# Normalised selective scan with a routed top-two expert feed-forward layer

A Trainium2 kernel in raw Bass, and a series of changes to it. Each change is traced through the code, then its result is given.

The prologue normalises 32 token tiles, transposes them into xT as fp16 high and low parts, splits the projection weights the same way and prepares the routing. A scan phase runs once per batch row over 4 chunks of 512 tokens and 32 (half, state) steps: TensorE projects into PSUM banks, ScalarE takes exponentials, GpSimd forms products and VectorE runs the scan and the sums. The row 0 scan also splits the expert weights into wsplit and scatters tokens into xs; the expert phase runs 39 blocks of 256 slots and writes ys; the row 1 scan also gathers ys and stores the output. Within a phase the engines are ordered by hand-counted semaphores, many preset so that double-buffered halves start out free, and each phase is its own `nc.Block()`.

## The inputs

The reference program's inputs, by name, type and shape:

~~~text
L0_attn_x: float32 [2, 2048, 256]
L0_attn_A: float32 [256, 16]
L0_attn_W_delta: float32 [256, 256]
L0_attn_delta_bias: float32 [256]
L0_attn_W_B: float32 [4096, 256]
L0_attn_W_C: float32 [4096, 256]
L0_ffn_W1: float32 [8, 256, 1024]
L0_ffn_b1: float32 [8, 1024]
L0_ffn_W2: float32 [8, 1024, 256]
L0_ffn_b2: float32 [8, 256]
L0_ffn_Wr: float32 [256, 8]
L0_ffn_br: float32 [8]
~~~

## The kernel

This version passes the check below. Parts that the changes do not touch are left out, as marked.

~~~python
from contextlib import ExitStack
import concourse.bass as bass
import concourse.mybir as mybir
from concourse.alu_op_type import AluOpType as ALU
F32 = mybir.dt.float32
F16 = mybir.dt.float16
I32 = mybir.dt.int32
U32 = mybir.dt.uint32
ACT = mybir.ActivationFunctionType
AX = mybir.AxisListType
P = 128
B, L, D = 2, 2048, 256
T = B * L
N = 16
E = 8
F = 1024
KC = D // P
FC = F // P
NT = T // P
CH = 512
CT = CH // P
NCH = T // CH
RCH = L // CH
EPS = 1e-5
WSCALE = 64.0
BT = 256
BS = BT // P
NBLK = 2 * T // BT + E - 1
NSLOT = NBLK * BT
MAXB = T // BT
BIG = 3.0e38
TILES = KC * N
PIECE = 1024
NPIECE = 4
class Chain:
    def __init__(self, eng, sem):
        self.eng, self.sem, self.n = eng, sem, 0
    def run(self, ins):
        self.n += 1
        ins.then_inc(self.sem, 1)
        self.eng.wait_ge(self.sem, self.n)
def project_z(nc, keep, out, c, done):
    for hf in range(KC):
        k = 0
        for kc in range(KC):
            for a, b in ((0, 0), (0, 1), (1, 0)):
                k += 1
                ins = nc.tensor.matmul(out[hf][:], keep["Wd"][:, a, kc, hf * P:(hf + 1) * P],
                                       keep["xT"][:, bass.ds(c, 1), b, kc, :].squeeze(1),
                                       start=(k == 1), stop=(k == 3 * KC))
    ins.then_inc(done, 1)
def softplus_parts(nc, act, keep, src, z_ready, z_count, chain, chain_at, taken, ln_done):
    act.wait_ge(z_ready, z_count)
    for hf in range(KC):
        bias = keep["dbias"][:, hf:hf + 1]
        nc.scalar.activation(keep["zt"][:, hf], src[hf][:], ACT.Abs, scale=1.0 / WSCALE, bias=bias).then_inc(chain, 1)
        ins = nc.scalar.activation(keep["rel"][:, hf], src[hf][:], ACT.Relu, scale=1.0 / WSCALE, bias=bias)
        if taken is not None:
            ins.then_inc(taken, 1)
    act.wait_ge(chain, chain_at + KC)
    nc.scalar.activation(keep["zt"][:], keep["zt"][:], ACT.Exp, scale=-1.0).then_inc(chain, 1)
    act.wait_ge(chain, chain_at + (KC + 1))
    nc.scalar.activation(keep["zt"][:], keep["zt"][:], ACT.Ln, bias=1.0).then_inc(ln_done, 1)
def prologue(nc, io, keep, banks, ctx):
    def sb(name, shape, dt):
        return ctx.enter_context(nc.sbuf_tensor(name, shape, dt))
    def sem(name):
        return ctx.enter_context(nc.semaphore(name))
    GN = 2
    GW = GN * D
    NG = N // GN
# ... lines 72 to 83 left out
    va = sb("va", [P, NT], F32)
    vb = sb("vb", [P, NT], F32)
    ident = keep["ident"]
    ones = sb("ones", [P, P], F16)
    tri = sb("tri", [P, P], F16)
    rev = sb("rev", [P, E], F32)
    thr = sb("thr", [P, MAXB], F32)
    blk = sb("blk", [P, NBLK], F32)
    one_r = sb("one_r", [P, NT * E], F32)
    wscale = sb("wscale", [P, 1], F32)
    zero = keep["yall"][:, NCH - 1, 0, 0:D]
    rel, zt, dcur = keep["rel"], keep["zt"], keep["dcur"]
    small_in = sem("small_in")
    wgrp_in = [sem("wgrp_in0"), sem("wgrp_in1")]
    XP = 4
    x_in = [sem(f"x_in{k}") for k in range(XP)]
    consts = sem("consts")
    zero_set = sem("zero_set")
    b_hi = sem("b_hi")
    b_lo = sem("b_lo")
    c_hi = sem("c_hi")
    c_lo = sem("c_lo")
    wd_hi = sem("wd_hi")
# ... lines 107 to 128 left out
    WB = keep["WB"][:].rearrange("p h c n d -> p h c (n d)")
    WC = keep["WC"][:].rearrange("p h c n d -> p h c (n d)")
    xT = keep["xT"]
    def router_sb(name):
        return sb(name, [P, NT, E], F32)
# ... lines 134 to 136 left out
    M = sb("M", [P, E, NT], F32)
# ... lines 138 to 151 left out
    def _(sp):
        for k in range(XP):
            tiles = slice(k * NT // XP, (k + 1) * NT // XP)
            sp.dma_start(xall[:, tiles, :], io["x_tok"][:, tiles, :]).then_inc(x_in[k], 16)
        sp.dma_start(stWd[:], io["WdT"].rearrange("(c p) m -> p c m", p=P)).then_inc(small_in, 16)
        sp.dma_start(stWr[:], io["Wr"].rearrange("(c p) m -> p c m", p=P)).then_inc(small_in, 16)
        sp.dma_start(brb[:], io["br"].partition_broadcast(P)).then_inc(small_in, 16)
        sp.dma_start(keep["A"][:], io["A"].rearrange("(h p) n -> p h n", p=P)).then_inc(small_in, 16)
        sp.dma_start(keep["dbias"][:], io["dbias"]).then_inc(small_in, 16)
        with sp.Fori(0, NG // 2) as i:
            for par in range(2):
                sp.wait_ge(b_lo, i * 2 + (par + 1))
                sp.wait_ge(c_lo, i * 2 + (par + 1))
                at = i * (2 * GW) + par * GW
                sp.dma_start(stB[:, par], wb_v[:, :, bass.ds(at, GW)]).then_inc(wgrp_in[par], 16)
                sp.dma_start(stC[:, par], wc_v[:, :, bass.ds(at, GW)]).then_inc(wgrp_in[par], 16)
        sp.wait_ge(zero_set, 1)
        sp.dma_start(io["xs"].rearrange("(p r) d -> p r d", p=P),
                     zero.unsqueeze(1).broadcast_to([P, NSLOT // P, D])).then_inc(keep["zeros_out"], 16)
    @block.gpsimd
    def _(pool):
        pool.sem_inc(c_lo, 2)
        nc.gpsimd.memset(zero, 0.0).then_inc(zero_set, 1)
        nc.gpsimd.memset(ident[:], 0.0)
        nc.gpsimd.memset(tri[:], 1.0)
        nc.gpsimd.memset(ones[:], 1.0)
        nc.gpsimd.memset(wscale[:], WSCALE)
        nc.gpsimd.memset(one_r[:], 1.0).then_inc(consts, 1)
        pool.wait_ge(consts, 1)
        nc.gpsimd.affine_select(out=ident[:], in_=ident[:], compare_op=ALU.not_equal, fill=1.0, base=0,
                                pattern=[[-1, P]], channel_multiplier=1)
        nc.gpsimd.affine_select(out=tri[:], in_=tri[:], compare_op=ALU.is_gt, fill=0.0, base=0,
                                pattern=[[1, P]], channel_multiplier=-1)
        nc.gpsimd.iota(rev[:], pattern=[[-1, E]], base=E, channel_multiplier=0,
                       allow_small_or_imprecise_dtypes=True)
        nc.gpsimd.iota(thr[:], pattern=[[BT, MAXB]], base=0, channel_multiplier=0,
                       allow_small_or_imprecise_dtypes=True)
        nc.gpsimd.iota(blk[:], pattern=[[1, NBLK]], base=0, channel_multiplier=0,
                       allow_small_or_imprecise_dtypes=True).then_inc(consts, 1)
        with pool.Fori(0, NG // 2) as i:
            for par in range(2):
                pool.wait_ge(c_hi, i * 2 + (par + 1))
                nc.gpsimd.tensor_tensor(stC[:, par], stC[:, par],
                                        wscale[:].unsqueeze(2).broadcast_to(list(stC[:, par].shape)),
                                        ALU.mult).then_inc(c_scaled, 1)
                pool.wait_ge(c_scaled, i * 2 + (par + 1))
                at = i * (2 * GW) + par * GW
                nc.gpsimd.tensor_tensor(WC[:, 1, :, bass.ds(at, GW)], stC[:, par], WC[:, 0, :, bass.ds(at, GW)],
                                        ALU.subtract).then_inc(c_lo, 1)
        pool.wait_ge(ln_ready, 1)
        nc.gpsimd.tensor_tensor(dcur[:, 0], rel[:, 0], zt[:, 0], ALU.add).then_inc(delta_ready, 1)
        pool.wait_ge(delta_ready, 1)
    @block.scalar
    def _(act):
        act.wait_ge(small_in, 80)
        nc.scalar.activation(stWd[:], stWd[:], ACT.Copy, scale=WSCALE).then_inc(act_chain, 1)
        nc.scalar.activation(stWr[:], stWr[:], ACT.Copy, scale=WSCALE).then_inc(act_chain, 1)
        act.wait_ge(act_chain, 2)
        nc.scalar.activation(Wd[:, 0], stWd[:], ACT.Copy).then_inc(wd_hi, 1)
        nc.scalar.activation(Wr[:, 0], stWr[:], ACT.Copy).then_inc(wd_hi, 1)
        act.wait_ge(var_ready, 1)
        nc.scalar.activation(va[:], vb[:], ACT.Sqrt).then_inc(std_ready, 1)
        def weight_group(i, par):
            at = i * (2 * GW) + par * GW
            act.wait_ge(wgrp_in[par], i * 32 + 32)
            nc.scalar.activation(WB[:, 0, :, bass.ds(at, GW)], stB[:, par], ACT.Copy, scale=WSCALE).then_inc(b_hi, 1)
            nc.scalar.activation(WC[:, 0, :, bass.ds(at, GW)], stC[:, par], ACT.Copy, scale=WSCALE).then_inc(c_hi, 1)
        with act.Fori(0, NCH // 2) as i:
            for par in range(2):
                weight_group(i, par)
                for kc in range(KC):
                    act.wait_ge(xt_ready, i * (2 * KC) + ((par + 2) * KC + kc + 1))
                    nc.scalar.activation(xt_at(0, kc, i, par), banks[par * KC + kc][:], ACT.Copy).then_inc(xt_hi, 1)
        softplus_parts(nc, act, keep, banks[4:6], z_ready, 1, z_chain, 0, None, ln_ready)
        act.wait_ge(gap_ready, 1)
        nc.scalar.activation(keep["w"][:, 1, :], keep["w"][:, 0, :], ACT.Exp).then_inc(gap_exp, 1)
    @block.vector
    def _(dve):
        v = nc.vector
        dve.sem_inc(xn_kept, 2)
        dve.sem_inc(b_lo, 2)
        dve.sem_inc(xt_lo, 2 * KC)
        for k in range(XP):
            dve.wait_ge(x_in[k], 16)
            with dve.Fori(k * NT // XP // 4, (k + 1) * NT // XP // 4) as i:
                for q in range(4):
                    one = bass.ds(i * 4 + q, 1)
                    v.bn_stats(stats[:, one, :].rearrange("p a b -> p (a b)"),
                               xall[:, one, :].rearrange("p a b -> p (a b)")).then_inc(stat_chain, 1)
        ch = Chain(dve, stat_chain)
        ch.n = NT
# ... lines 243 to 262 left out
        with dve.Fori(0, NCH // 2) as i:
            for par in range(2):
                dve.wait_ge(xn_kept, i * 2 + (par + 1))
                dve.wait_ge(xt_ready, i * (2 * KC) + KC * (par + 1))
                for q in range(CT):
                    t = i * (2 * CT) + (par * CT + q)
                    ins = v.tensor_scalar(xcur[:, par, q, :], xall[:, bass.ds(t, 1), :].rearrange("p a b -> p (a b)"),
                                          mean[:, bass.ds(t, 1)], rstd[:, bass.ds(t, 1)],
                                          ALU.subtract, ALU.mult)
                ins.then_inc(xn_ready, 1)
                dve.wait_ge(xn_ready, i * 2 + (par + 1))
                v.tensor_scalar(xall[:, bass.ds(i * (2 * CT) + par * CT, CT), :], xcur[:, par], 1.0, None,
                                ALU.mult).then_inc(xn_kept, 1)
            for par in range(2):
                at = i * (2 * GW) + par * GW
                dve.wait_ge(b_hi, i * 2 + (par + 1))
                v.scalar_tensor_tensor(WB[:, 1, :, bass.ds(at, GW)], stB[:, par], WSCALE, WB[:, 0, :, bass.ds(at, GW)],
                                       ALU.mult, ALU.subtract).then_inc(b_lo, 1)
                for kc in range(KC):
                    dve.wait_ge(xt_hi, i * (2 * KC) + (par * KC + kc + 1))
                    v.tensor_tensor(xt_at(1, kc, i, par), banks[par * KC + kc][:], xt_at(0, kc, i, par),
                                    ALU.subtract).then_inc(xt_lo, 1)
        dve.wait_ge(sc_ready, NCH)
        dve.wait_ge(consts, 2)
        def per_token(ap):
            return ap.unsqueeze(2).broadcast_to([P, NT, E])
        def per_expert(ap):
            return ap.unsqueeze(1).broadcast_to([P, NT, E])
# ... lines 291 to 334 left out
    def _(pe):
        mm = nc.tensor.matmul
        pe.sem_inc(xt_ready, 2 * KC)
        pe.wait_ge(consts, 2)
        pe.wait_ge(wd_lo, 2)
        with pe.Fori(0, NCH // 2) as i:
            for par in range(2):
                pe.wait_ge(xn_ready, i * 2 + par + 1)
                pe.wait_ge(xt_lo, i * (2 * KC) + KC * (par + 1))
                for kc in range(KC):
                    for q in range(CT):
                        ins = nc.tensor.transpose(banks[par * KC + kc][:, q * P:(q + 1) * P],
                                                  xcur[:, par, q, kc * P:(kc + 1) * P], ident[:])
                    ins.then_inc(xt_ready, 1)
            for par in range(2):
                at = i * (2 * CH) + par * CH
                pe.wait_ge(xt_lo, i * (2 * KC) + (par + 3) * KC)
                for q in range(CT):
                    n = 0
                    for kc in range(KC):
                        for a, b in ((0, 0), (0, 1), (1, 0), (1, 1)):
                            n += 1
                            ins = mm(banks[6][:, bass.ds(i * (2 * CT * E) + (par * CT + q) * E, E)],
                                     xt_at(a, kc, i, par, q * P, P), Wr[:, b, kc, :],
                                     start=(n == 1), stop=(n == 4 * KC))
                ins.then_inc(sc_ready, 1)
        project_z(nc, keep, banks[4:6], 0, z_ready)
        pe.wait_ge(cnt_ready, 1)
        mm(banks[7][:, 0:E], tri[:], rowc[:], start=True, stop=True)
        mm(banks[7][:, E:2 * E], ones[:], rowc[:], start=True, stop=True).then_inc(cnt_sum, 1)
def scan_phase(nc, io, keep, banks, ctx, row):
    split_weights, combine = row == 0, row == 1
    def sb(name, shape, dt):
        return ctx.enter_context(nc.sbuf_tensor(f"{name}_{row}", shape, dt))
    def sem(name):
        return ctx.enter_context(nc.semaphore(f"{name}_{row}"))
    AR = 4
# ... lines 372 to 396 left out
    U_CR, UX_CR, H_CR, HC_CR, ACC_CR, ST_CR, D_CR = 2, 1, AR, 2, 1, AR, 1
    ACCS = TILES - KC
    Z_AT, Z_LOG, D_NEXT, D_HERE = 3, 6, 20, 2
# ... lines 400 to 408 left out
    if combine:
        gat = xT[:, 0:RCH].rearrange("p a b c d -> p (a b c d)").bitcast(F32).rearrange(
            "p (g q k d) -> p g q k d", g=2, q=CT, k=2)
        ycur = sb("ycur", [P, 2, KC, CH], F32)
        xres = sb("xres", [P, 2, CT, D], F32)
        ob = sb("ob", [P, 2, CT, D], F32)
        sidx = sb("sidx", [P, 2, 2, CT], U32)
        ycur_done = sem("ycur_done")
        idx_done = sem("idx_done")
        turned = sem("turned")
        gathered = [sem("gathered0"), sem("gathered1")]
        xres_in = [sem("xres_in0"), sem("xres_in1")]
        o_ready = sem("o_ready")
        closing_ready = sem("closing_ready")
        o_step = sem("o_step")
        out_sent = [sem("out_sent0"), sem("out_sent1")]
    STEPS = 2 * CT
    def tile(s):
        return s // N, s % N
    def chunk(t, c):
        return t[:, bass.ds(c + row * RCH, 1)].squeeze(1)
    def group_chunk(c, g, last):
        return NCH - 1 if last and g == 0 else c + 3 * g
    def group_at(c, g, last):
        return c * 2 + (1 - g if last else g)
    def group_tiles(c, g, last):
        return bass.ds(group_chunk(c, g, last) * CT, CT)
    def chunks(eng, body):
        if combine:
            with eng.Fori(0, RCH - 1) as c:
                body(c, False)
            body(RCH - 1, True)
        else:
            with eng.Fori(0, RCH) as c:
                body(c, False)
    def add_x(eng, ops, c, g, last, done):
        eng.wait_ge(xres_in[g], c * 16 + 16)
        eng.wait_ge(o_step, group_at(c, g, last) * STEPS + 2 * STEPS)
        ops.tensor_tensor(ob[:, g], ob[:, g], xres[:, g], ALU.add).then_inc(done, 1)
    PIECES = E * NPIECE // RCH
    EPC = E // RCH
    STRIDE = 3
    def store_piece(sp, c, k):
        ex = c * EPC + k // NPIECE
        sp.wait_ge(p_lo, c * PIECES + (k + 1 + 2))
        sp.dma_start(io["wsplit"][bass.ds(ex, 1), :, k % NPIECE, :, :].rearrange("a p h f -> p (a h) f"),
                     whl[:, k % 2]).then_inc(piece_out[k % 2], 16)
    block = ctx.enter_context(nc.Block())
    @block.sync
    def _(sp):
        if split_weights:
            with sp.Fori(0, RCH) as c:
                for k in range(PIECES):
                    par = k % 2
                    ex = c * EPC + k // NPIECE
                    pc = k % NPIECE
                    sp.wait_ge(p_lo, c * PIECES + (k + 1))
                    if pc < KC:
                        src = io["W1"][bass.ds(ex, 1), pc * P:(pc + 1) * P, :].rearrange("a p f -> p (a f)")
                        sp.dma_start(wst[:, par, :], src).then_inc(piece_in[par], 16)
                    else:
                        fc = (pc - KC) * (FC // 2)
                        src = io["W2"][bass.ds(ex, 1), fc * P:(fc + FC // 2) * P, :]\
                            .rearrange("a (c p) d -> p (a c) d", p=P)
                        sp.dma_start(wst[:, par, :].rearrange("p (c d) -> p c d", d=D), src).then_inc(piece_in[par], 16)
                    if k >= 1:
                        store_piece(sp, c, k - 1)
                store_piece(sp, c, PIECES - 1)
            for par in range(2):
                sp.wait_ge(piece_out[par], (RCH * PIECES // 2 + 1) * 16)
        def body(c, last):
            order = (1, 0) if last else (0, 1)
            for g in order:
                sp.wait_ge(o_ready, c * 2 + (g + 1))
                sp.dma_start(xres[:, g], io["x_tok"][:, group_tiles(c, g, last), :]).then_inc(xres_in[g], 16)
            for g in order:
                if last and g == 0:
                    sp.wait_ge(closing_ready, 1)
                else:
                    sp.wait_ge(o_ready, group_at(c, g, last) + 3)
                sp.dma_start(io["out_tok"][:, group_tiles(c, g, last), :], ob[:, g]).then_inc(out_sent[g], 16)
        if combine:
            chunks(sp, body)
            for g in range(2):
                sp.wait_ge(out_sent[g], (RCH + 1) * 16)
    @block.scalar
    def _(act):
        act.sem_inc(state_saved, ST_CR)
        if split_weights:
            act.wait_ge(keep["zeros_out"], 16)
        act.sem_inc(z_taken, KC)
        def save_state(c, s):
            act.wait_ge(h_done, c * TILES + (s + 1 + H_CR))
            nc.scalar.activation(state[:, s:s + 1], hb[:, s % AR, CH - 1:CH], ACT.Copy).then_inc(state_saved, 1)
        def body(c, last):
            for s in range(TILES):
                hf, n = tile(s)
                if n == 0:
                    act.wait_ge(delta_done, c * 2 + (hf + 1))
                act.wait_ge(h_done, c * TILES + (s + 1))
                nc.scalar.activation(aexp[:, s % AR], dcur[:, hf, :], ACT.Exp,
                                     scale=A[:, hf, n:n + 1]).then_inc(a_ready, 1)
                if s >= 3:
                    save_state(c, s - 3)
                if s == Z_LOG and not last:
                    act.wait_ge(delta_done, c * 2 + 2)
                    softplus_parts(nc, act, keep, Ops, z_ready, c + 1, z_chain, c * (KC + 1), z_taken, ln_done)
                if split_weights and s % STRIDE == 1 and s // STRIDE < PIECES:
                    k = s // STRIDE
                    par = k % 2
                    act.wait_ge(piece_in[par], (c * (PIECES // 2) + (k // 2 + 1)) * 16)
                    nc.scalar.activation(wst[:, par, :], wst[:, par, :], ACT.Copy, scale=WSCALE).then_inc(p_scaled, 1)
                    act.wait_ge(piece_out[par], (c * (PIECES // 2) + (k // 2 + 1)) * 16)
                    act.wait_ge(p_scaled, c * PIECES + (k + 1))
                    nc.scalar.activation(whl[:, par, 0, :], wst[:, par, :], ACT.Copy).then_inc(p_hi, 1)
                if combine and s in (5, 19) and not (last and s == 5):
                    take_y(c, s // 19, last)
            for s in range(TILES - 3, TILES):
                save_state(c, s)
            if last:
                take_y(c, 0, last)
        def take_y(c, g, last):
            act.wait_ge(acc_done, (c + (1 if last and g == 0 else 0)) * ACCS + 1)
            act.wait_ge(turned, group_at(c, g, last) + 1)
            nc.scalar.activation(ycur[:, g], yall[:, bass.ds(group_chunk(c, g, last), 1)].squeeze(1), ACT.Copy,
                                 scale=1.0 / (WSCALE * WSCALE)).then_inc(ycur_done, 1)
        chunks(act, body)
    @block.gpsimd
    def _(pool):
        pool.sem_inc(ux_done, UX_CR)
        pool.sem_inc(delta_done, D_CR)
        if split_weights:
            pool.sem_inc(p_lo, 2)
            pool.sem_inc(piece_out[0], 16)
            pool.sem_inc(piece_out[1], 16)
            pool.wait_ge(keep["zeros_out"], 16)
        if combine:
            pool.sem_inc(out_sent[0], 16)
            pool.sem_inc(out_sent[1], 16)
            pool.sem_inc(o_ready, 2)
        def body(c, last, scatter=()):
            pool.wait_ge(ux_done, c * TILES + 1)
            nc.gpsimd.tensor_tensor(x32[:], chunk(xT, c)[:, 0], chunk(xT, c)[:, 1], ALU.add).then_inc(x32_done, 1)
            pool.wait_ge(x32_done, c + 1)
            if combine:
                pool.wait_ge(o_ready, c * 2 + 2)
                for g in range(2):
                    ins = nc.gpsimd.tensor_copy(sidx[:, g], keep["slot"][:, :, group_tiles(c, g, last)])
                ins.then_inc(idx_done, 1)
                pool.wait_ge(idx_done, c + 1)
            for s in range(TILES):
                hf, n = tile(s)
                pool.wait_ge(u_done, c * TILES + (s + 1 + U_CR))
                pool.wait_ge(h_done, c * TILES + (s + AR - 1))
                nc.gpsimd.tensor_tensor(uxb[:, s % 2], ub[:, s % 2], x32[:, hf], ALU.mult).then_inc(ux_done, 1)
                if s == D_HERE:
                    pool.wait_ge(a_ready, c * TILES + 1)
                    nc.gpsimd.tensor_tensor(dcur[:, 1], rel[:, 1], zt[:, 1], ALU.add).then_inc(delta_done, 1)
                if s == D_NEXT and not last:
                    pool.wait_ge(a_ready, c * TILES + N)
                    pool.wait_ge(ln_done, c + 1)
                    nc.gpsimd.tensor_tensor(dcur[:, 0], rel[:, 0], zt[:, 0], ALU.add).then_inc(delta_done, 1)
                if split_weights and s % STRIDE == 2 and s // STRIDE < PIECES:
                    k = s // STRIDE
                    par = k % 2
                    pool.wait_ge(p_hi, c * PIECES + (k + 1))
                    nc.gpsimd.tensor_tensor(whl[:, par, 1, :], wst[:, par, :], whl[:, par, 0, :],
                                            ALU.subtract).then_inc(p_lo, 1)
                for i, k in scatter[s // 2:s // 2 + 1] if s % 2 == 0 else ():
                    nc.gpsimd.indirect_dma_start(
                        out=io["xs"], out_offset=bass.IndirectOffsetOnAxis(keep["slot"][:, k, i:i + 1], 0),
                        in_=keep["xall"][:, i, :], in_offset=None).then_inc(keep["scattered"], 16)
                if combine and s == 19 and not last:
                    add_x(pool, nc.gpsimd, c, 0, last, o_ready)
                if combine and s == 31:
                    add_x(pool, nc.gpsimd, c, 1, last, o_ready)
                if combine and s < 4 * CT:
                    g, q, k = s // (2 * CT), s % (2 * CT) // 2, s % 2
                    nc.gpsimd.indirect_dma_start(
                        out=gat[:, g, q, k, :], out_offset=None, in_=io["ys"],
                        in_offset=bass.IndirectOffsetOnAxis(sidx[:, g, k, q:q + 1], 0)).then_inc(gathered[g], 16)
        if split_weights:
            todo = [(i, k) for i in range(NT) for k in range(2)]
            for c in range(RCH):
                body(c, False, todo[c * len(todo) // RCH:(c + 1) * len(todo) // RCH])
            pool.wait_ge(keep["scattered"], len(todo) * 16)
        else:
            chunks(pool, body)
    @block.vector
    def _(dve):
# ... lines 599 to 606 left out
        def u_op(c, s):
            dve.wait_ge(a_ready, c * TILES + (s + 1))
            dve.wait_ge(B_ready, c * TILES + (s + 1))
            v.scalar_tensor_tensor(ub[:, s % 2], aexp[:, s % AR], -1.0, Bps[s % 2][:], ALU.add,
                                   ALU.mult).then_inc(u_done, 1)
        def scan_op(c, s):
            dve.wait_ge(ux_done, c * TILES + (s + 1 + UX_CR))
            dve.wait_ge(state_saved, c * TILES + (s + 1))
            v.tensor_tensor_scan(hb[:, s % AR], aexp[:, s % AR], uxb[:, s % 2], state[:, s:s + 1],
                                 ALU.mult, ALU.add).then_inc(h_done, 1)
        def hc_op(c, s):
            hf, n = tile(s)
# ... lines 619 to 621 left out
            v.scalar_tensor_tensor(dst, hb[:, s % AR], keep["rA"][:, hf, n:n + 1], Cps[s % 2][:], ALU.mult,
                                   ALU.mult).then_inc(hc_done, 1)
        def acc_op(c, s):
            hf, n = tile(s)
# ... lines 626 to 629 left out
            dst = chunk(yall, c)[:, hf] if n == N - 1 else Yps[hf][:]
            v.tensor_tensor(dst, Yps[hf][:], hcb[:, s % 2], ALU.add).then_inc(acc_done, 1)
        def out_op(c, g, k, last):
            q = k % CT
            at = group_at(c, g, last)
            tok = bass.ds(group_chunk(c, g, last) * CT + q, 1)
            if k < CT:
                if k == 0:
                    dve.wait_ge(gathered[g], c * (2 * CT * 16) + 2 * CT * 16)
                    dve.wait_ge(out_sent[g], c * 16 + 16)
                    dve.wait_ge(turned, at + 3)
                v.scalar_tensor_tensor(ob[:, g, q], gat[:, g, q, 0], keep["w"][:, 0, tok],
                                       Ops[q // 2][:, q % 2 * D:(q % 2 + 1) * D], ALU.mult, ALU.add).then_inc(o_step, 1)
            elif k < STEPS:
                dve.wait_ge(o_step, at * STEPS + (q + 1 + STEPS))
                v.scalar_tensor_tensor(ob[:, g, q], gat[:, g, q, 1], keep["w"][:, 1, tok], ob[:, g, q],
                                       ALU.mult, ALU.add).then_inc(o_step, 1)
            else:
                add_x(dve, v, c, g, last, closing_ready)
        def body(c, last):
            for s in range(TILES):
                u_op(c, s)
                if s >= 1:
                    scan_op(c, s - 1)
                if s >= 2:
                    acc_op(c, s - 2)
                if s >= 1:
                    hc_op(c, s - 1)
                if combine and not last and 10 <= s < 10 + STEPS:
                    out_op(c, 0, s - 10, last)
                if combine and 22 <= s < 22 + STEPS:
                    out_op(c, 1, s - 22, last)
            scan_op(c, TILES - 1)
            acc_op(c, TILES - 2)
            hc_op(c, TILES - 1)
            acc_op(c, TILES - 1)
            if last:
                for k in range(STEPS + 1):
                    out_op(c, 0, k, last)
        chunks(dve, body)
    @block.tensor
    def _(pe):
        mm = nc.tensor.matmul
        if combine:
            pe.sem_inc(turned, 2)
        def project(bank, W, c, s, done):
            hf, n = tile(s)
            k = 0
            for kc in range(KC):
                for a, b in ((0, 0), (0, 1), (1, 0)):
                    k += 1
                    ins = mm(bank[:], W[:, a, kc, n, hf * P:(hf + 1) * P], chunk(xT, c)[:, b, kc, :],
                             start=(k == 1), stop=(k == 3 * KC))
            ins.then_inc(done, 1)
        def project_c(c, s):
            pe.wait_ge(hc_done, c * TILES + (s + 1))
            project(Cps[s % 2], WC, c, s, C_ready)
        def turn(c, g, last):
            pe.wait_ge(ycur_done, group_at(c, g, last) + 1)
            pe.wait_ge(o_step, group_at(c, g, last) * STEPS + CT)
            pe.wait_ge(z_taken, (c + (0 if last else 1)) * KC + KC)
            for q in range(CT):
                for hf in range(KC):
                    col = q % 2 * D + hf * P
                    ins = nc.tensor.transpose(Ops[q // 2][:, col:col + P], ycur[:, g, hf, q * P:(q + 1) * P],
                                              keep["ident"][:])
            ins.then_inc(turned, 1)
        def body(c, last):
            for s in range(TILES):
                pe.wait_ge(u_done, c * TILES + (s + 1))
                project(Bps[s % 2], WB, c, s, B_ready)
                if s >= 1:
                    project_c(c, s - 1)
                if s == Z_AT and not last:
                    if combine:
                        pe.wait_ge(o_step, c * (2 * STEPS) + CT)
                    pe.wait_ge(z_taken, c * KC + KC)
                    project_z(nc, keep, Ops, c + (row * RCH + 1), z_ready)
                if combine and s == 8 and not last:
                    turn(c, 0, last)
                if combine and s == 21:
                    turn(c, 1, last)
            project_c(c, TILES - 1)
            if last:
                turn(c, 0, last)
        chunks(pe, body)
def expert_phase(nc, io, keep, banks, ctx):
    def sb(name, shape, dt):
        return ctx.enter_context(nc.sbuf_tensor(name, shape, dt))
    def sem(name):
        return ctx.enter_context(nc.semaphore(name))
# ... lines 721 to 741 left out
    hhi_done = sem("hhi_done")
    hlo_done = sem("hlo_done")
    y_taken = sem("y_taken")
    PAIRS = FC // 2
    xs_v = io["xs"].rearrange("(b s p) d -> p b s d", s=BS, p=P)
    ys_v = io["ys"].rearrange("(b s p) d -> p b s d", s=BS, p=P)
    block = ctx.enter_context(nc.Block())
    @block.sync
    def _(sp):
        def load_slots(b, par):
            sp.wait_ge(T_done, b + 1)
            sp.dma_start(xb[:, par], xs_v[:, bass.ds(b, 1)].rearrange("p b s d -> p (b s) d")).then_inc(xb_in[par], 16)
        def load_w1(b, par):
            ex = sp.value_load(keep["eblk"][0:1, bass.ds(b, 1)], min_val=0, max_val=E - 1)
            sp.wait_ge(H_done, b * PAIRS + PAIRS)
            sp.wait_ge(gelu_done, b * FC + FC)
            sp.dma_start(w1[:, par], io["wsplit"][bass.ds(ex, 1), :, 0:KC].rearrange("a p c h f -> p (a c) h f"))\
                .then_inc(w1_in[par], 16)
            sp.dma_start(b1[:, par], io["b1"][bass.ds(ex, 1)].rearrange("a p c -> p (a c)")).then_inc(w1_in[par], 16)
        def store(b, par):
            sp.wait_ge(y_taken, b + (1 + 2))
            sp.dma_start(ys_v[:, bass.ds(b, 1)].rearrange("p b s d -> p (b s) d"), yo[:, par]).then_inc(y_out[par], 16)
        sp.sem_inc(y_out[0], 16)
        sp.sem_inc(y_out[1], 16)
        sp.wait_ge(keep["scattered"], 2 * NT * 16)
        load_slots(0, 0)
        load_w1(0, 0)
        load_slots(1, 1)
        load_w1(1, 1)
        load_slots(2, 0)
        load_w1(2, 0)
        load_slots(3, 1)
        with sp.Fori(0, (NBLK - 5) // 2) as i:
            for m in range(2):
                load_w1(i * 2 + (m + 3), (m + 1) % 2)
                load_slots(i * 2 + (m + 4), m)
                store(i * 2 + m, m)
        load_w1(NBLK - 2, 1)
        load_slots(NBLK - 1, 0)
        store(NBLK - 5, 0)
        load_w1(NBLK - 1, 0)
        for b in range(NBLK - 4, NBLK):
            store(b, b % 2)
        sp.wait_ge(y_out[0], (NBLK // 2 + 2) * 16)
        sp.wait_ge(y_out[1], (NBLK // 2 + 1) * 16)
    @block.gpsimd
    def _(pool):
        def load(b, par):
            ex = pool.value_load(keep["eblk"][0:1, bass.ds(b, 1)], min_val=0, max_val=E - 1)
            pool.wait_ge(y_taken, b + 1)
            pool.dma_start(w2[:, par].rearrange("p c h f d -> p c h (f d)"),
                           io["wsplit"][bass.ds(ex, 1), :, KC:NPIECE].rearrange("a p c h f -> p (a c) h f"))\
                .then_inc(w2_in[par], 16)
            pool.dma_start(b2[:, par], io["b2"][bass.ds(ex, 1), :].broadcast_to([P, D])).then_inc(w2_in[par], 16)
        pool.wait_ge(w1_in[0], 32)
        with pool.Fori(0, NBLK // 2) as i:
            for par in range(2):
                load(i * 2 + par, par)
        load(NBLK - 1, 0)
    @block.tensor
    def _(pe):
        mm = nc.tensor.matmul
        pe.sem_inc(T_done, 2)
        pe.sem_inc(H_done, 2 * PAIRS)
        pe.sem_inc(Y_done, 2)
        def turn(b, par, half):
            pe.wait_ge(xb_in[par], half * 16 + 16)
            pe.wait_ge(xlo_done, b + 1)
            for kc in range(KC):
                for s in range(BS):
                    ins = nc.tensor.transpose(Tps[par][:, kc * BT + s * P:kc * BT + (s + 1) * P],
                                              xb[:, par, s, kc * P:(kc + 1) * P], keep["ident"][:])
            ins.then_inc(T_done, 1)
        def hidden(b, par, half):
            pe.wait_ge(xlo_done, b + 1 + 2)
            pe.wait_ge(w1_in[par], half * 32 + 32)
            for fc in range(FC):
                if fc % 2 == 0:
                    pe.wait_ge(gelu_done, b * FC + (FC + fc + 2))
                k = 0
                for kc in range(KC):
                    for a, c in ((0, 0), (0, 1), (1, 0)):
                        k += 1
                        ins = mm(Hps[fc // 2][:, fc % 2 * BT:(fc % 2 + 1) * BT], w1[:, par, kc, a, fc * P:(fc + 1) * P],
                                 xbt[:, par, c, kc, :], start=(k == 1), stop=(k == 3 * KC))
                if fc % 2 == 1:
                    ins.then_inc(H_done, 1)
        def down(b, par, half):
            pe.wait_ge(w2_in[par], half * 32 + 32)
            pe.wait_ge(y_taken, b + 1)
            pe.wait_ge(hlo_done, b * 2 + 2 + 4)
            for s in range(BS):
                k = 0
                for fc in range(FC):
                    for a, c in ((0, 0), (0, 1), (1, 0)):
                        k += 1
                        ins = mm(Yps[par][:, s * D:(s + 1) * D], hs[:, par, a, fc, s * P:(s + 1) * P],
                                 w2[:, par, fc // (FC // 2), c, fc % (FC // 2), :],
                                 start=(k == 1), stop=(k == 3 * FC))
            ins.then_inc(Y_done, 1)
        turn(0, 0, 0)
        hidden(0, 0, 0)
        turn(1, 1, 0)
        with pe.Fori(0, NBLK // 2 - 1) as i:
            hidden(i * 2 + 1, 1, i)
            turn(i * 2 + 2, 0, i + 1)
            down(i * 2, 0, i)
            hidden(i * 2 + 2, 0, i + 1)
            turn(i * 2 + 3, 1, i + 1)
            down(i * 2 + 1, 1, i)
        hidden(NBLK - 2, 1, NBLK // 2 - 1)
        turn(NBLK - 1, 0, NBLK // 2)
        down(NBLK - 3, 0, NBLK // 2 - 1)
        hidden(NBLK - 1, 0, NBLK // 2)
        down(NBLK - 2, 1, NBLK // 2 - 1)
        down(NBLK - 1, 0, NBLK // 2)
    @block.scalar
    def _(act):
        act.sem_inc(gelu_done, 2 * FC)
        def x_high(b, par):
            act.wait_ge(T_done, b + 1 + 2)
            act.wait_ge(H_done, b * PAIRS + PAIRS)
            nc.scalar.activation(xbt[:, par, 0].rearrange("p c s -> p (c s)"), Tps[par][:], ACT.Copy).then_inc(xhi_done, 1)
        def gelus(b, par, half):
            act.wait_ge(w1_in[par], half * 32 + 32)
            for fc in range(FC):
                if fc % 2 == 0:
                    act.wait_ge(H_done, b * PAIRS + (fc // 2 + 1 + 2 * PAIRS))
                if fc % (FC // 2) == 0:
                    act.wait_ge(hlo_done, b * 2 + (fc // (FC // 2) + 1 + 2))
                nc.scalar.activation(h32[:, fc, :], Hps[fc // 2][:, fc % 2 * BT:(fc % 2 + 1) * BT],
                                     ACT.Gelu_apprx_tanh, bias=b1[:, par, fc:fc + 1],
                                     scale=1.0 / WSCALE).then_inc(gelu_done, 1)
        x_high(0, 0)
        with act.Fori(0, NBLK // 2) as i:
            gelus(i * 2, 0, i)
            x_high(i * 2 + 1, 1)
            gelus(i * 2 + 1, 1, i)
            x_high(i * 2 + 2, 0)
        gelus(NBLK - 1, 0, NBLK // 2)
    @block.vector
    def _(dve):
        v = nc.vector
        dve.sem_inc(xlo_done, 2)
        dve.sem_inc(hlo_done, 4)
        dve.sem_inc(y_taken, 2)
        def x_low(b, par):
            dve.wait_ge(xhi_done, b + 1)
            v.tensor_tensor(xbt[:, par, 1].rearrange("p c s -> p (c s)"), Tps[par][:],
                            xbt[:, par, 0].rearrange("p c s -> p (c s)"), ALU.subtract).then_inc(xlo_done, 1)
        def split_h(b, par):
            dve.wait_ge(Y_done, b + 1)
            for q in range(2):
                fs = slice(q * (FC // 2), (q + 1) * (FC // 2))
                dve.wait_ge(gelu_done, b * FC + ((q + 1) * (FC // 2) + 2 * FC))
                v.tensor_copy(hs[:, par, 0, fs, :], h32[:, fs, :]).then_inc(hhi_done, 1)
                dve.wait_ge(hhi_done, b * 2 + (q + 1))
                v.tensor_tensor(hs[:, par, 1, fs, :], h32[:, fs, :], hs[:, par, 0, fs, :],
                                ALU.subtract).then_inc(hlo_done, 1)
        def take_y(b, par, half):
            dve.wait_ge(Y_done, b + 1 + 2)
            dve.wait_ge(y_out[par], half * 16 + 16)
            v.scalar_tensor_tensor(yo[:, par], Yps[par][:].rearrange("p (s d) -> p s d", d=D), 1.0 / WSCALE,
                                   b2[:, par].unsqueeze(1).broadcast_to([P, BS, D]), ALU.mult,
                                   ALU.add).then_inc(y_taken, 1)
        x_low(0, 0)
        split_h(0, 0)
        x_low(1, 1)
        with dve.Fori(0, NBLK // 2 - 1) as i:
            split_h(i * 2 + 1, 1)
            x_low(i * 2 + 2, 0)
            take_y(i * 2, 0, i)
            split_h(i * 2 + 2, 0)
            x_low(i * 2 + 3, 1)
            take_y(i * 2 + 1, 1, i)
        split_h(NBLK - 2, 1)
        x_low(NBLK - 1, 0)
        take_y(NBLK - 3, 0, NBLK // 2 - 1)
        split_h(NBLK - 1, 0)
        take_y(NBLK - 2, 1, NBLK // 2 - 1)
        take_y(NBLK - 1, 0, NBLK // 2)
def program(nc, io):
    io["xs"] = nc.dram_tensor("xs", [NSLOT, D], F32).ap()
    io["ys"] = nc.dram_tensor("ys", [NSLOT, D], F32).ap()
    io["wsplit"] = nc.dram_tensor("wsplit", [E, P, NPIECE, 2, PIECE], F16).ap()
    io["x_tok"] = io["x"].rearrange("b (i p) d -> p (b i) d", p=P)
    io["out_tok"] = io["out"].rearrange("b (i p) d -> p (b i) d", p=P)
    with ExitStack() as ctx:
        keep = {}
        def kp(name, shape, dt):
            keep[name] = ctx.enter_context(nc.sbuf_tensor(f"k_{name}", shape, dt))
# ... lines 933 to 947 left out
        keep["scattered"] = ctx.enter_context(nc.semaphore("scattered"))
        keep["zeros_out"] = ctx.enter_context(nc.semaphore("zeros_out"))
        banks = [ctx.enter_context(nc.psum_tensor(f"bank{i}", [P, 512], F32)) for i in range(8)]
        with ExitStack() as rows:
            keep["xall"] = rows.enter_context(nc.sbuf_tensor("xall", [P, NT, D], F32))
# ... lines 953 to 960 left out
def kernel(**inputs):
# ... lines 962 to 981 left out
    io = {k: nc.dram_tensor(f"in_{k}", v.shape, mybir.dt.from_np(v.dtype), kind="ExternalInput").ap()
          for k, v in arrays.items()}
    io["out"] = nc.dram_tensor("out", (B, L, D), F32, kind="ExternalOutput").ap()
# ... lines 985 to 988 left out
~~~

## The check

Each version is built for the chip and then run in the instruction-level simulator with its race detector on. The run must end, and the outputs must be finite and agree with the reference within bounds. A version can fail by a data race (a PSUM bank conflict among them), a semaphore race, a deadlock, NaN or inf, wrong values, a read of memory that it has not written, or a refusal by the build. The simulator fills memory that was never written with NaN and refuses most reads of bytes that still belong to an earlier tile.

## Change 1, to the kernel above

~~~diff
--- before.py
+++ after.py
@@ -175,7 +175,6 @@
         nc.gpsimd.memset(ident[:], 0.0)
         nc.gpsimd.memset(tri[:], 1.0)
         nc.gpsimd.memset(ones[:], 1.0)
-        nc.gpsimd.memset(wscale[:], WSCALE)
         nc.gpsimd.memset(one_r[:], 1.0).then_inc(consts, 1)
         pool.wait_ge(consts, 1)
         nc.gpsimd.affine_select(out=ident[:], in_=ident[:], compare_op=ALU.not_equal, fill=1.0, base=0,
@@ -191,9 +190,7 @@
         with pool.Fori(0, NG // 2) as i:
             for par in range(2):
                 pool.wait_ge(c_hi, i * 2 + (par + 1))
-                nc.gpsimd.tensor_tensor(stC[:, par], stC[:, par],
-                                        wscale[:].unsqueeze(2).broadcast_to(list(stC[:, par].shape)),
-                                        ALU.mult).then_inc(c_scaled, 1)
+                nc.gpsimd.tensor_scalar(stC[:, par], stC[:, par], WSCALE, 0.0, ALU.mult, ALU.add).then_inc(c_scaled, 1)
                 pool.wait_ge(c_scaled, i * 2 + (par + 1))
                 at = i * (2 * GW) + par * GW
                 nc.gpsimd.tensor_tensor(WC[:, 1, :, bass.ds(at, GW)], stC[:, par], WC[:, 0, :, bass.ds(at, GW)],
~~~

The change drops the memset of wscale and scales stC on GpSimd with a tensor_scalar by the immediates WSCALE and 0.0 instead of a tensor_tensor with broadcast wscale. Two things are to be checked: whether the new instruction leaves WSCALE times the loaded weights in stC for the subtraction into WC, and whether no remaining instruction reads wscale.

GpSimd waits for c_hi at `i * 2 + (par + 1)`, so ScalarE has finished reading that half of stC for `WC[:, 0, ...]`, and the half still holds the loaded weights. The new instruction computes stC * 64.0 + 0.0 in place. A power of two only moves the exponent, and adding zero keeps the value, so the subtraction gets the operand that the broadcast 64.0 gave it. The increment of c_scaled stays on this instruction, one for each of 8 groups, and `pool.wait_ge(c_scaled, i * 2 + (par + 1))` holds the subtraction until that group is scaled. Sync refills the half for group G at c_lo G + 1; with the preset of 2, that means the subtraction of group G - 2 is complete.

wscale stood in the memset and as the second input of the tensor_tensor, and the diff removes both. WSCALE and 0.0 now travel inside the instruction, so its one memory input is `stC[:, par]`, filled by the DMA that ScalarE awaited through wgrp_in. The buffer that remains allocated supplies no operand here.

Verdict: it passes the check.

Result: the version passed the check.

## Change 2, to the kernel above

~~~diff
--- before.py
+++ after.py
@@ -748,11 +748,10 @@
     block = ctx.enter_context(nc.Block())
     @block.sync
     def _(sp):
-        def load_slots(b, par):
+        def load(b, par):
+            ex = sp.value_load(keep["eblk"][0:1, bass.ds(b, 1)], min_val=0, max_val=E - 1)
             sp.wait_ge(T_done, b + 1)
             sp.dma_start(xb[:, par], xs_v[:, bass.ds(b, 1)].rearrange("p b s d -> p (b s) d")).then_inc(xb_in[par], 16)
-        def load_w1(b, par):
-            ex = sp.value_load(keep["eblk"][0:1, bass.ds(b, 1)], min_val=0, max_val=E - 1)
             sp.wait_ge(H_done, b * PAIRS + PAIRS)
             sp.wait_ge(gelu_done, b * FC + FC)
             sp.dma_start(w1[:, par], io["wsplit"][bass.ds(ex, 1), :, 0:KC].rearrange("a p c h f -> p (a c) h f"))\
@@ -764,24 +763,16 @@
         sp.sem_inc(y_out[0], 16)
         sp.sem_inc(y_out[1], 16)
         sp.wait_ge(keep["scattered"], 2 * NT * 16)
-        load_slots(0, 0)
-        load_w1(0, 0)
-        load_slots(1, 1)
-        load_w1(1, 1)
-        load_slots(2, 0)
-        load_w1(2, 0)
-        load_slots(3, 1)
-        with sp.Fori(0, (NBLK - 5) // 2) as i:
-            for m in range(2):
-                load_w1(i * 2 + (m + 3), (m + 1) % 2)
-                load_slots(i * 2 + (m + 4), m)
-                store(i * 2 + m, m)
-        load_w1(NBLK - 2, 1)
-        load_slots(NBLK - 1, 0)
-        store(NBLK - 5, 0)
-        load_w1(NBLK - 1, 0)
-        for b in range(NBLK - 4, NBLK):
-            store(b, b % 2)
+        load(0, 0)
+        load(1, 1)
+        with sp.Fori(0, NBLK // 2 - 1) as i:
+            for par in range(2):
+                load(i * 2 + (2 + par), par)
+                store(i * 2 + par, par)
+        load(NBLK - 1, 0)
+        store(NBLK - 3, 0)
+        store(NBLK - 2, 1)
+        store(NBLK - 1, 0)
         sp.wait_ge(y_out[0], (NBLK // 2 + 2) * 16)
         sp.wait_ge(y_out[1], (NBLK // 2 + 1) * 16)
     @block.gpsimd
@@ -793,7 +784,6 @@
                            io["wsplit"][bass.ds(ex, 1), :, KC:NPIECE].rearrange("a p c h f -> p (a c) h f"))\
                 .then_inc(w2_in[par], 16)
             pool.dma_start(b2[:, par], io["b2"][bass.ds(ex, 1), :].broadcast_to([P, D])).then_inc(w2_in[par], 16)
-        pool.wait_ge(w1_in[0], 32)
         with pool.Fori(0, NBLK // 2) as i:
             for par in range(2):
                 load(i * 2 + par, par)
~~~

The change merges load_slots and load_w1 into one load on sync, issues loads two blocks ahead of stores, and drops GpSimd's initial wait on w1_in[0]. Two things are to be checked: whether each wait in load and store can be met by turn, hidden, down and take_y without needing a later sync instruction, and whether eblk and wsplit are complete before GpSimd's first load.

load(b) waits for T_done b + 1, H_done 4b + 4 and gelu_done 8b + 8. With presets 2, 8 and 16 these ask for turn, hidden and gelus of block b - 2. store(b) waits for y_taken b + 3, preset 2, so for take_y(b) and down(b). Sync issues load(b + 2), then store(b). Ahead of down(b), TensorE has hidden(b + 1) and turn(b + 2), whose loads are already issued; hidden(b) needs load(b), and take_y(b) asks y_out only for store(b - 2). Every wait points backwards. Loads and stores cover blocks 0 to 38, giving the closing counts 21 * 16 and 20 * 16.

In row 0 sync ends behind piece_out at 17 * 16 per parity: the preset 16 plus all 16 stores of wsplit. Engines leave a block together, which the kernel already needs: row 1's gathers of ys wait on no y_out and rest on sync's closing waits. So wsplit is complete. No printed line of the expert phase writes eblk. Sync's first read of it stands behind scattered at 2 * NT * 16 = 1024, and GpSimd itself waited for 64 * 16 = 1024 in row 0.

Verdict: it passes the check.

Result: the version passed the check.

## Change 3, on top of change 1

~~~diff
--- before.py
+++ after.py
@@ -90,7 +90,6 @@
     thr = sb("thr", [P, MAXB], F32)
     blk = sb("blk", [P, NBLK], F32)
     one_r = sb("one_r", [P, NT * E], F32)
-    wscale = sb("wscale", [P, 1], F32)
     zero = keep["yall"][:, NCH - 1, 0, 0:D]
     rel, zt, dcur = keep["rel"], keep["zt"], keep["dcur"]
     small_in = sem("small_in")
@@ -268,8 +267,7 @@
                                           ALU.subtract, ALU.mult)
                 ins.then_inc(xn_ready, 1)
                 dve.wait_ge(xn_ready, i * 2 + (par + 1))
-                v.tensor_scalar(xall[:, bass.ds(i * (2 * CT) + par * CT, CT), :], xcur[:, par], 1.0, None,
-                                ALU.mult).then_inc(xn_kept, 1)
+                v.tensor_copy(xall[:, bass.ds(i * (2 * CT) + par * CT, CT), :], xcur[:, par]).then_inc(xn_kept, 1)
             for par in range(2):
                 at = i * (2 * GW) + par * GW
                 dve.wait_ge(b_hi, i * 2 + (par + 1))
@@ -416,7 +414,6 @@
         gathered = [sem("gathered0"), sem("gathered1")]
         xres_in = [sem("xres_in0"), sem("xres_in1")]
         o_ready = sem("o_ready")
-        closing_ready = sem("closing_ready")
         o_step = sem("o_step")
         out_sent = [sem("out_sent0"), sem("out_sent1")]
     STEPS = 2 * CT
@@ -438,10 +435,10 @@
         else:
             with eng.Fori(0, RCH) as c:
                 body(c, False)
-    def add_x(eng, ops, c, g, last, done):
+    def add_x(eng, ops, c, g, last):
         eng.wait_ge(xres_in[g], c * 16 + 16)
         eng.wait_ge(o_step, group_at(c, g, last) * STEPS + 2 * STEPS)
-        ops.tensor_tensor(ob[:, g], ob[:, g], xres[:, g], ALU.add).then_inc(done, 1)
+        ops.tensor_tensor(ob[:, g], ob[:, g], xres[:, g], ALU.add).then_inc(o_ready, 1)
     PIECES = E * NPIECE // RCH
     EPC = E // RCH
     STRIDE = 3
@@ -479,10 +476,7 @@
                 sp.wait_ge(o_ready, c * 2 + (g + 1))
                 sp.dma_start(xres[:, g], io["x_tok"][:, group_tiles(c, g, last), :]).then_inc(xres_in[g], 16)
             for g in order:
-                if last and g == 0:
-                    sp.wait_ge(closing_ready, 1)
-                else:
-                    sp.wait_ge(o_ready, group_at(c, g, last) + 3)
+                sp.wait_ge(o_ready, group_at(c, g, last) + 3)
                 sp.dma_start(io["out_tok"][:, group_tiles(c, g, last), :], ob[:, g]).then_inc(out_sent[g], 16)
         if combine:
             chunks(sp, body)
@@ -576,9 +570,9 @@
                         out=io["xs"], out_offset=bass.IndirectOffsetOnAxis(keep["slot"][:, k, i:i + 1], 0),
                         in_=keep["xall"][:, i, :], in_offset=None).then_inc(keep["scattered"], 16)
                 if combine and s == 19 and not last:
-                    add_x(pool, nc.gpsimd, c, 0, last, o_ready)
+                    add_x(pool, nc.gpsimd, c, 0, last)
                 if combine and s == 31:
-                    add_x(pool, nc.gpsimd, c, 1, last, o_ready)
+                    add_x(pool, nc.gpsimd, c, 1, last)
                 if combine and s < 4 * CT:
                     g, q, k = s // (2 * CT), s % (2 * CT) // 2, s % 2
                     nc.gpsimd.indirect_dma_start(
@@ -642,7 +636,7 @@
                 v.scalar_tensor_tensor(ob[:, g, q], gat[:, g, q, 1], keep["w"][:, 1, tok], ob[:, g, q],
                                        ALU.mult, ALU.add).then_inc(o_step, 1)
             else:
-                add_x(dve, v, c, g, last, closing_ready)
+                add_x(dve, v, c, g, last)
         def body(c, last):
             for s in range(TILES):
                 u_op(c, s)
~~~

The change removes the wscale buffer, copies xcur into xall with tensor_copy, and replaces closing_ready with o_ready in add_x and the sync waits. Two things are to be checked: whether in the last chunk each o_ready count that sync awaits implies that the add_x on the stored half of ob is finished, and whether the tensor_copy leaves in xall the values that xcur holds.

Row 1 has chunks c = 0 to 3. o_ready is preset to 2 and gains six from GpSimd's add_x in chunks 0 to 2, so chunk 3 begins its adds at 8. There GpSimd adds xres into ob[:, 1] at s == 31, and VectorE adds into ob[:, 0] after its last out_op steps; both now increment o_ready. Sync waits for 6 + 3 = 9 before it stores ob[:, 1], then for 7 + 3 = 10 before ob[:, 0]. Ten needs both adds. Nine needs only one of them.

Before its add VectorE waits for gathered[0], out_sent[0], turned, o_step and xres_in[0]. GpSimd's add at s == 31 increments none of these, so VectorE can be first and raise o_ready from 8 to 9. Sync's wait for 9 then passes with ob[:, 1] still being summed: a race on the semaphore, and on hardware an incomplete half is stored.

The tensor_copy reads xcur behind xn_ready, moves the same elements that the multiply by 1.0 moved, and keeps the xn_kept increment. The version it starts from scales stC by immediates, so that instruction loses nothing with wscale.

Verdict: it fails with a semaphore race.

Result: the version failed with a semaphore race.

~~~text
SemaphoreRace: DVE (I-6742) increments semaphore 197:o_ready_1 from 9 to 10 and is not ordered after SP (I-4773)'s wait for it >= 9, which can be met by Pool (I-5624) (incremented it to 9) and also by this update: on hardware the wait may pass after either.
~~~
